# A change to a kernel

A Trainium2 kernel in raw Bass. Each change is traced through the code before it is run; then its result is given, and at the end why.

## The inputs

From the reference program:

~~~python
kernel_name = 'mk_lm_tower_d1_tok_ids256_r4_54f523'
~~~

The reference program's inputs, by name, type and shape:

~~~text
x: int32 [32, 512]
L0_tok_ple_table: float32 [32000, 512]
L0_attn_Wq: float32 [64, 64]
L0_attn_bq: float32 [64]
L0_attn_Wk: float32 [64, 64]
L0_attn_bk: float32 [64]
L0_attn_Wv: float32 [64, 64]
L0_attn_bv: float32 [64]
L0_attn_Wg: float32 [64, 192]
L0_attn_bg: float32 [192]
L0_attn_input_bias: float32 [64]
L0_attn_norm_scale: float32 [64]
L0_ffn_ln1_w: float32 [64]
L0_ffn_ln2_w: float32 [64]
L0_ffn_wq: float32 [64, 64]
L0_ffn_wk: float32 [32, 64]
L0_ffn_wv: float32 [32, 64]
L0_ffn_wo: float32 [64, 64]
L0_ffn_router_w: float32 [8, 64]
L0_ffn_w1: float32 [8, 170, 64]
L0_ffn_w2: float32 [8, 64, 170]
L0_ffn_w3: float32 [8, 170, 64]
~~~

## The kernel

This version passes the check below. Parts that the changes do not touch are left out, as marked.

~~~python
import numpy as np
import concourse.bass as bass
from concourse import mybir
from concourse.alu_op_type import AluOpType as ALU
from contextlib import ExitStack
B, T, D = 32, 512, 64
P = 128
NP = B // 2
NT = T // P
G = 2 * NT
VOCAB, HIDDEN, LAYER = 32000, 512, 3
L = 64
NC = T // L
NH, NKV, HD = 4, 2, 16
NE, HID = 8, 170
# ... lines 16 to 19 left out
PIECES = 3
def tower(nc, a):
    f32, bf16, i32 = mybir.dt.float32, mybir.dt.bfloat16, mybir.dt.int32
    ACT, AX = mybir.ActivationFunctionType, mybir.AxisListType.X
    pe, act, dve, pool, sp = nc.tensor, nc.scalar, nc.vector, nc.gpsimd, nc.sync
    ctx = ExitStack()
    def sb(name, shape, dt=f32):
        return ctx.enter_context(nc.sbuf_tensor(name, shape, dt))
    def dram(name, shape, dt):
        return nc.dram_tensor(name, shape, dt, kind="Internal").ap()
    with ctx:
# ... lines 31 to 33 left out
        chunkmask = sb("chunkmask", [P, P])
# ... lines 35 to 40 stand in the diff
        ibias = sb("ibias", [P, 1])
# ... lines 42 to 56 left out
        idxc = sb("idxc", [P, G], i32)
        x0 = sb("x0", [P, G, D])
        xr = sb("xr", [P, G, D])
        st = sb("st", [P, 8, G])
        xc = sb("xc", [P, G, D])
        xn = xc
        xsq = sb("xsq", [P, G, D])
# ... lines 64 to 69 left out
        mext = sb("mext", [P, T + 1])
# ... lines 71 to 73 left out
        uT = sb("uT", [P, T])
        ek = sb("ek", [P, T])
        wdec = sb("wdec", [P, T])
# ... lines 77 to 88 left out
        mt = sb("mt", [P, 24, G])
        h1 = sb("h1", [P, G, D])
        y0 = sb("y0", [P, G, D])
        hc = sb("hc", [P, G, D])
        ho = ht
        hn = sb("hn", [P, G, D])
# ... lines 95 to 100 left out
        qp = sb("qp", [P, PIECES, T], bf16)
        kp = sb("kp", [D, PIECES, T], bf16)
# ... lines 103 to 109 left out
        pr = sb("pr", [P, 2, NH, T])
# ... lines 111 to 117 stand in the diff
        xb = sb("xb", [P, 2, T], bf16)
        xres = sb("xres", [D, T])
        x2p = sb("x2p", [D, T], bf16)
        lg = sb("lg", [P, 15, G, NE])
        ls = sb("ls", [P, 12, G])
# ... lines 123 to 127 left out
        x2sq = xsq
        fl = pr[:, 0, 0:2, :].rearrange("p a t -> p (a t)").rearrange("p (g a d) -> p g a d", a=2, d=D)
# ... lines 130 to 140 left out
        qscr = dram("qscr", [PIECES * HD, 2 * NH, T], bf16)
# ... lines 142 to 153 stand in the diff
                    b0=[("hnT", 1)], b1=[("t1", 1)], b2=[("t2", 1)], b3=[("t1", 2)], b4=[("t2", 2)], b5=[("va", 1)],
                    b22=[("mrow", 1)], a32=[("yn", 1)], a33=[("yn", 2)], a34=[("ynT", 1)], a35=[("x2", 1), ("hx", 1)],
                    e0=[("xf", 1)], e1=[("xf", 2)], e2=[("lg", 1)], e3=[("wT", 1)], c23=[("ot", 1)])
        TENANTS = [step for step in ORDER if step in READ]
        NTH = {step: 1 + [t for t in TENANTS if t[0] == step[0]].index(step) for step in TENANTS}
        BANK, taken = {}, 0
        for step in TENANTS:
# ... lines 161 to 164 left out
        for step in ORDER:
# ... lines 166 to 173 left out
            if step == "b23":
                for bank in (0, 1, 5):
                    USERS[bank].append((step, [("pexp", 4 * 2 * NH)]))
# ... lines 177 to 191 stand in the diff
            pe_h1=2 * NJ, pe_g=2 * NJ, pe_h3=2 * NJ, pe_down=NJ)
        s = {name: ctx.enter_context(nc.semaphore(name)) for name in PER}
        loaded = ctx.enter_context(nc.semaphore("loaded"))
        cleared = ctx.enter_context(nc.semaphore("cleared"))
# ... lines 196 to 198 left out
        def upto(name, n, k=1):
            return n * PER[name] + k
        def full(name, n):
            return upto(name, n, PER[name])
        def later(n):
            return type(n) is not int or n > 0
# ... lines 205 to 207 left out
        def before(step, bank, it, stages):
# ... lines 209 to 212 left out
            else:
                last = active(it - 1) if type(it) is int else list(SKEW)
# ... lines 215 to 219 left out
        def run(program, engine):
# ... lines 221 to 224 left out
            for it in range(NP, NP + SKEW["c"]):
# ... lines 226 to 254 stand in the diff
        @block.sync
        def _(_e):
            for dst, name in ((ident, "ident"), (maskf, "maskf"), (chunkmask, "chunkmask"), (batchmask, "batchmask"),
# ... lines 258 to 261 left out
                sp.dma_start(dst if type(dst) is bass.AP else dst[(slice(None),) * len(dst.shape)], a[name]).then_inc(loaded, 16)
# ... lines 263 to 265 left out
            def program(it, stages):
# ... lines 267 to 273 stand in the diff
                        sp.wait_ge(s["p3"], upto("p3", n, 2))
                        sp.dma_start(kscr.rearrange("(p d) g t -> (d g) p t", p=PIECES),
                                     kp[:, :, :]).then_inc(s["qk_out"], 16)
                        sp.wait_ge(s["qk_out"], full("qk_out", n))
                        for dst, src, at, rows, frm in (
# ... lines 279 to 287 left out
                    if step == "c23":
                        sp.wait_ge(s["ot"], upto("ot", n))
                        for b in range(2):
                            dst = a["out"][bass.ds(n * 2 + b, 1), :, :].rearrange("o (i p) d -> p (o i) d", p=P)
                            src = ot[:, :, :].rearrange("p (i b) d -> p i b d", b=2)[:, :, b, :]
# ... lines 293 to 296 left out
        def _(_e):
            def mm(out, lhsT, rhs, start=True, stop=True, **k):
                return pe.matmul(out, lhsT, rhs, start=start, stop=stop, **k)
            def four(step, src):
                misc = banks[BANK[step]]
                for t in range(NT):
                    last = pe.transpose(misc[:, t * P:(t + 1) * P], src(t), ident[:, :])
                last.then_inc(s[PE_OF[step[0]]], 1)
# ... lines 305 to 311 stand in the diff
                pe.wait_ge(s["hh"], upto("hh", n, 2 * j + 2))
                for b in range(2):
                    last = mm(obank[D * b:D * b + D, :], w2[0:rows, j, :], hh[0:rows, j % 2, b, :],
                              start=j == 0, stop=j == NJ - 1)
                last.then_inc(s["pe_down"], 1)
            def pv(n, k):
# ... lines 318 to 322 left out
                for h in range(NH):
                    last = mm(ybank[32 * h:32 * h + 32, t * P:T], va[:, t, b * NKV + h // 2, :],
                              pr[:, k % 2, h, 0:T - t * P], start=t == 0, stop=t == NT - 1)
                last.then_inc(s["pe_pv"], 1)
            def program(it, stages):
                for step in [x for x in ORDER if x[0] in stages]:
# ... lines 329 to 334 left out
                    if step == "g4":
                        pe.wait_ge(s["xn"], upto("xn", n))
                        four(step, lambda t: xn[:, 2 * t:2 * t + 2, :].rearrange("p b d -> p (b d)"))
                    if c == "g" and 5 <= k <= 9:
# ... lines 339 to 345 stand in the diff
                        four(step, lambda t: kT[:, t * P:(t + 1) * P])
                    if step == "m1":
                        pe.wait_ge(s["uT"], upto("uT", n))
                        four(step, lambda t: uT[:, t * P:(t + 1) * P])
                    if step in ("m2", "m3"):
                        b = k - 2
                        for t in range(NT):
                            last = mm(misc[:, t * P:(t + 1) * P], kT[D * b:D * b + D, t * P:(t + 1) * P],
                                      qT[D * b:D * b + D, t * P:(t + 1) * P])
                        done(step, last)
                    if step in ("m4", "m5"):
# ... lines 357 to 360 left out
                        for q in range(NT - par):
                            last = mm(misc[:, q * P:(q + 1) * P], utok[L * par:L * par + L, q, :],
# ... lines 363 to 506 left out
        def _(_e):
            act.wait_ge(loaded, 16 * 25)
            def program(it, stages):
                for step in [x for x in ORDER if x[0] in stages]:
                    n = it - SKEW[step[0]]
                    misc = banks[BANK[step]] if step in BANK else None
                    c, k = step[0], int(step[1:])
# ... lines 514 to 521 stand in the diff
                    if step == "g5":
                        if later(n):
# ... lines 524 to 531 left out
                    if step == "g10":
                        act.wait_ge(s["gx"], full("gx", n))
                        act.activation(ab[:, :, :], mn[:, :, :], ACT.Abs).then_inc(s["gabs"], 1)
                        act.wait_ge(s["gabs"], upto("gabs", n))
# ... lines 536 to 551 stand in the diff
                        act.activation(xr[:, :, :], x0[:, :, :], ACT.Copy).then_inc(s["xres"], 1)
                    if step in ("m0", "m1"):
# ... lines 554 to 565 left out
                    if step == "m11":
                        act.wait_ge(s["pe_mem"], upto("pe_mem", n, NTH[step]))
                        act.activation(mt[:, 18, :], misc[:, 0:G], ACT.Abs).then_inc(s["dabs"], 1)
# ... lines 569 to 591 stand in the diff
                        if later(n):
                            act.wait_ge(s["pe_pv"], full("pe_pv", n - 1))
# ... lines 594 to 600 left out
                    if c == "b" and 23 <= k <= 30:
# ... lines 602 to 608 left out
                        for h in range(NH):
                            act.wait_ge(s["pe_st"], upto("pe_st", n, q * NH + h + 1))
                            act.activation(pr[:, q % 2, h, 0:T - t * P], ering[(q * NH + h) % 3][:, 0:T - t * P],
                                           ACT.Exp).then_inc(s["pexp"], 1)
                    if step == "b31":
                        act.wait_ge(s["pe_pv"], upto("pe_pv", n, 8))
                        act.activation(yT[:, 1, :], ybank[:, :], ACT.Copy).then_inc(s["yT"], 1)
# ... lines 616 to 626 stand in the diff
                            if later(n):
                                act.wait_ge(s["pe_h3"], full("pe_h3", n - 1))
                        act.activation(xf[:, k, :], misc[:, :], ACT.Copy, scale=ln2[:, 0:1]).then_inc(s["xf"], 1)
# ... lines 630 to 638 stand in the diff
                        act.wait_ge(s["pe_prep"], upto("pe_prep", n, NTH[step]))
                        act.activation(wT[0:PIECES * NE, :, :].rearrange("p b t -> p (b t)"),
                                       misc[:, :].bitcast(bf16)[0:PIECES * NE, :], ACT.Copy).then_inc(s["wT"], 1)
                    if step == "e4":
# ... lines 643 to 657 left out
        def _(_e):
# ... lines 659 to 661 left out
            def link(ins):
                nonlocal casts
                casts += 1
                ins.then_inc(cast, 1)
                dve.wait_ge(cast, casts)
# ... lines 667 to 678 left out
            for lo in range(0, NP * G, NP * G):
                fx, fn = mn[:, 0, 0:NP * G], mn[:, 2, 0:NP * G]
                link(dve.tensor_copy(out=fx, in_=idx[:, :]))
                link(ts(out=fn, in0=fx, scalar1=0.0, scalar2=float(VOCAB), op0=ALU.is_lt, op1=ALU.mult))
                link(tt(out=fx, in0=fx, in1=fn, op=ALU.add))
                link(ts(out=fx, in0=fx, scalar1=0.0, scalar2=float(VOCAB - 1), op0=ALU.max, op1=ALU.min))
# ... lines 685 to 691 stand in the diff
                    misc = banks[BANK[step]] if step in BANK else None
                    c, k = step[0], int(step[1:])
                    if step == "f1":
                        dve.wait_ge(s["x0"], full("x0", n))
                        dve.tensor_reduce(out=st[:, 6, :], in_=x0[:, :, :], axis=AX, op=ALU.add).then_inc(s["g_sum"], 1)
                        dve.wait_ge(s["g_sum"], upto("g_sum", n))
                        ts(out=st[:, 7, :], in0=st[:, 6, :], scalar1=-1.0 / D, scalar2=None,
                           op0=ALU.mult).then_inc(s["g_nm"], 1)
                        dve.wait_ge(s["g_nm"], upto("g_nm", n))
                        tt(out=xc[:, :, :], in0=x0[:, :, :], in1=bc(st[:, 7, :], D), op=ALU.add).then_inc(s["xc"], 1)
                    if step == "f2":
                        dve.wait_ge(s["xsq"], upto("xsq", n))
# ... lines 704 to 725 stand in the diff
                        dve.wait_ge(s["li"], upto("li", n))
                        dve.wait_ge(s["lf"], upto("lf", n))
                        lf = mn[:, 1, :]
                        dve.tensor_tensor_scan(out=mext[:, 1:T + 1], data0=lf, data1=li[:, :], initial=0.0, op0=ALU.add,
# ... lines 730 to 732 left out
                        tt(out=starts, in0=starts, in1=mext[:, 0:T].rearrange("p (c l) -> p c l", l=L)[:, :, 0],
                           op=ALU.add).then_inc(s["lfc"], 1)
                        dve.wait_ge(s["lfc"], upto("lfc", n))
                        dve.tensor_tensor_scan(out=gcum[:, :], data0=restart[:, :], data1=lf, initial=0.0,
                                               op0=ALU.mult, op1=ALU.add).then_inc(s["gcum"], 1)
                        dve.wait_ge(s["gcum"], upto("gcum", n))
# ... lines 739 to 745 stand in the diff
                            op1=ALU.mult).then_inc(s["uT"], 1)
# ... lines 747 to 752 stand in the diff
                                               op0=ALU.mult, op1=ALU.add).then_inc(s["nst"], 1)
                    if step in ("m2", "m3"):
# ... lines 755 to 777 left out
                    if step == "m12":
                        dve.wait_ge(s["dabs"], upto("dabs", n))
                        ts(out=mt[:, 18, :], in0=mt[:, 18, :], scalar1=1e-6, scalar2=None,
                           op0=ALU.max).then_inc(s["den"], 1)
                        dve.wait_ge(s["den"], upto("den", n))
# ... lines 783 to 801 stand in the diff
                        ts(out=mt[:, 20, :], in0=mt[:, 18, :], scalar1=-1.0 / D, scalar2=None,
# ... lines 803 to 828 stand in the diff
                        dve.wait_ge(s["pe_attn"], upto("pe_attn", n, NTH[step]))
                        if k in (1, 3):
                            if later(n):
                                dve.wait_ge(s["p2"], full("p2", n - 1))
# ... lines 833 to 836 left out
                    if c == "b" and 6 <= k <= 21:
                        b, t = (k - 6) // 2 // NT, (k - 6) // 2 % NT
                        for u in range((k - 6) * 2, (k - 6) * 2 + 2):
                            h = u % NH
                            dve.wait_ge(s["pe_s"], upto("pe_s", n, u + 1))
                            dve.tensor_reduce(out=nm[:, t, b * NH + h:b * NH + h + 1], in_=sring[u % 2][:, 0:(t + 1) * P],
                                              axis=AX, op=ALU.max, negate=True).then_inc(s["smax"], 1)
# ... lines 844 to 855 left out
                    if step in ("a32", "a33"):
# ... lines 857 to 863 left out
                        for t in range(NT):
                            r = slice(t * NH, (t + 1) * NH)
                            last = tt(out=yn[:, t, b, :, :], in0=y[:, r, 0:HD], in1=bc(rden[:, b, r], HD), op=ALU.mult)
                        last.then_inc(s["yn"], 1)
                    if step == "a35":
# ... lines 869 to 871 left out
                        tt(out=x2[:, :, :], in0=y, in1=y0b[:, :, :], op=ALU.add).then_inc(s["x2"], 1)
                        dve.wait_ge(s["hy"], upto("hy", n))
# ... lines 874 to 891 stand in the diff
                        tt(out=xa[D:P, k, :], in0=xf[D:P, k, :], in1=xb[D:P, k, :],
                           op=ALU.subtract).then_inc(s["xahi"], 1)
                    if step == "e2":
                        dve.wait_ge(s["pe_prep"], upto("pe_prep", n, NTH[step]))
# ... lines 896 to 913 stand in the diff
                        link(tt(out=x[3], in0=x[2], in1=bc(r[2], NE), op=ALU.mult))
                        most(3, x[3])
                        link(tt(out=x[4], in0=x[3], in1=bc(r[3], NE), op=ALU.is_equal))
                        link(tt(out=x[5], in0=x[4], in1=order, op=ALU.mult))
# ... lines 918 to 952 left out
                    if step == "c23":
                        dve.wait_ge(s["pe_moe"], upto("pe_moe", n, NTH[step]))
                        dve.wait_ge(s["hxc"], upto("hxc", n))
                        tt(out=ot[:, :, :].rearrange("p g d -> p (g d)"), in0=misc[:, :],
                           in1=ot[:, :, :].rearrange("p g d -> p (g d)"), op=ALU.add).then_inc(s["ot"], 1)
            run(program, dve)
        @block.gpsimd
        def _(_e):
# ... lines 961 to 967 stand in the diff
                pool.wait_ge(cleared, presets)
            pool.wait_ge(cast, CASTS)
            def program(it, stages):
                for step in [x for x in ORDER if x[0] in stages]:
                    n = it - SKEW[step[0]]
                    misc = banks[BANK[step]] if step in BANK else None
                    if step == "f0":
                        if later(n):
                            pool.wait_ge(s["x0"], full("x0", n - 1))
                        pool.tensor_copy(out=idxc[:, :], in_=idx[:, bass.ds(n * G, G)]).then_inc(s["idxc"], 1)
# ... lines 978 to 980 left out
                        if later(n):
                            pool.wait_ge(s["xc"], upto("xc", n - 1))
                        tt(out=pad[:, 0:1], in0=nscale[:, 0:1], in1=nscale[:, 0:1], op=ALU.mult)
                        for g in range(G):
# ... lines 985 to 991 stand in the diff
                        pool.wait_ge(s["qT"], upto("qT", n))
# ... lines 993 to 998 stand in the diff
                    if step == "m5":
                        pool.wait_ge(s["dlt"], full("dlt", n))
# ... lines 1001 to 1006 stand in the diff
                        pool.wait_ge(s["hos"], upto("hos", n))
                        if later(n):
                            pool.wait_ge(s["hy"], upto("hy", n - 1))
                        tt(out=h1[:, :, :], in0=ho[:, :, :], in1=xr[:, :, :], op=ALU.add).then_inc(s["h1"], 1)
# ... lines 1011 to 1043 stand in the diff
    def bd(w):
        z = np.zeros((2 * w.shape[0], 2 * w.shape[1]), np.float32)
        z[:w.shape[0], :w.shape[1]] = w
        z[w.shape[0]:, w.shape[1]:] = w
# ... lines 1048 to 1113 left out
~~~

## The check

Each version is built for the chip and then run in the instruction-level simulator with its race detector on. The run must end, and the outputs must be finite and agree with the reference within bounds. A version can fail by a data race, a semaphore race, a deadlock, NaN or inf, wrong values, a read of memory that it has not written, or a refusal by the build. The simulator fills memory that was never written with NaN and refuses most reads of bytes that still belong to an earlier tile.

## Change 1, to the kernel above

~~~diff
--- before.py
+++ after.py
@@ -35,6 +35,7 @@
         batchmask = sb("batchmask", [P, P])
         restart = sb("restart", [P, T])
         onesbd = sb("onesbd", [P, 2])
+        half3 = sb("half3", [P, 2 * G])
         rev = sb("rev", [P, NE])
         proj = sb("proj", [P, 6, P])
         bias = sb("bias", [P, 6])
@@ -111,7 +112,7 @@
         yT = sb("yT", [P, 2, T])
         rden = sb("rden", [P, 2, NT * NH])
         x2 = sb("x2", [P, G, D])
-        bt = sb("bt", [P, 8, G])
+        bt = sb("bt", [P, 7, G])
         hx = sb("hx", [P, G, D])
         xf = sb("xf", [P, 2, T])
         xa = sb("xa", [P, 2, T], bf16)
@@ -142,12 +143,12 @@
         kscr = dram("kscr", [PIECES * HD, 2 * NKV, T], bf16)
         mscr = dram("mscr", [PIECES, 2 * NH, T], bf16)
         SKEW = dict(f=0, g=1, m=2, b=3, a=4, e=4, c=5)
-        ORDER = ("b0 c0 m0 c1 b1 c2 b2 m1 c3 b3 a32 c4 b4 a33 m2 c5 m3 b5 c6 m4 a34 c7 m5 c8 a35 m6 c9 m7 c10 b6 m8 c11 "
-                 "b7 m9 c12 b8 m10 g4 c13 b9 m11 c14 b10 g5 c15 b11 g6 c16 b12 g7 c17 b13 g8 c18 b14 g9 c19 b15 c20 b16 "
-                 "c21 b17 c22 a36 b18 b19 m12 a37 c23 b20 b21 b22 m13 e0 e1 g10 m14 g11 e2 m15 b23 g12 f0 b24 m16 b25 "
-                 "e3 b26 m17 b27 e4 f1 b28 f2 b29 f3 b30 b31").split()
+        ORDER = ("b0 c0 m0 c1 b1 m1 c2 b2 a32 c3 b3 m2 c4 b4 a33 c5 b38 b5 m3 c6 b39 m4 c7 b40 m5 c8 b41 a34 c9 m6 a35 "
+                 "c10 m7 m8 c11 m9 a36 c12 b42 m10 a37 c13 m11 g4 c14 g5 b6 c15 g6 b7 c16 g7 b8 m12 c17 g8 b9 m13 c18 g9 b10 "
+                 "m14 c19 b11 g17 c20 b12 a38 m15 c21 b13 f0 c22 b14 m16 e0 b15 g10 e1 b16 c23 b17 e5 b18 e2 g11 b19 m17 "
+                 "e6 b20 e7 g12 b21 b22 e8 g13 g14 b23 g15 e3 b24 g16 b25 e4 b26 f1 b27 b28 f2 b29 b30 f3 b31").split()
         READ = dict(g4=[("xT", 1)], g5=[("qT", 1)], g6=[("kT", 1)], g7=[("gx", 1)], g8=[("gx", 2)], g9=[("gx", 3)],
-                    g12=[("uT", 1)],
+                    g15=[("uT", 1)],
                     m0=[("ktok", 1)], m1=[("utok", 1)], m2=[("atm", 1)], m3=[("atm", 2)], m4=[("dlt", 1)],
                     m5=[("dlt", 2)], m7=[("stT", 1)], m8=[("stT", 2)], m9=[("hgT", 1)], m10=[("ht", 1)],
                     m11=[("dabs", 1)],
@@ -177,15 +178,15 @@
             if step == "b24":
                 USERS[2].append((step, [("yT", 2)]))
         PER = dict(
-            idxc=1, x0=16 * G, xres=1, g_sum=1, g_nm=1, xc=1, xsq=1, g_var=1, g_dve=4, g_act=2, xn=1,
+            idxc=1, x0=16 * G, xres=1, g_sum=1, g_nm=1, xc=1, xsq=1, g_var=1, g_v=1, g_bits=1, g_half=1, g_guess=1, g_newton=12, xn=1,
             xT=1, qT=1, kT=1, gx=3, gabs=1, gexp=1, gln=1, lsi=1, lf=1, lso=1, si=1, so=1, li=1, mscan=1, lfc=1,
             gcum=1, aw=1, ae=1, wexp=1, eexp=1, uT=1, ek=1, wdec=1, nst=1, wqx=1, prod=1, hw=1,
             ktok=1, utok=1, atm=2, dlt=2, dltw=1, state=NC - 2, stT=2, hgT=1, ht=1, dabs=1, den=1, rd=1, hsq=1, hsum=1, rd2=1,
-            hms=1, mh_dve=4, mh_act=2, hf=1, ho=1, hos=1, h1=1, m_sum=1, m_nm=1, hc=1, hsq2=1, m_var=1, ml_dve=4,
-            ml_act=2, m_a=1, m_b=1, mr_dve=4, mr_act=2, rr=1, hn=1, y0=1,
+            hms=1, mh_v=1, mh_bits=1, mh_half=1, mh_guess=1, mh_newton=12, hf=1, ho=1, hos=1, h1=1, m_sum=1, m_nm=1, hc=1, hsq2=1, m_var=1, ml_v=1, mr_v=1,
+            ml_bits=1, ml_half=1, ml_guess=1, ml_newton=12, hn=1, y0=1,
             hy=1, y0b=1, hnT=1, t1=2, t2=2, qr=2, p1=2, r1=2, p2=2, p3=2, qk_out=32, qk_in=16 * 7, va=1, smax=4 * 2 * NH,
             mp=5, mrow=1, m_out=16, m_in=16, pexp=4 * 2 * NH, yT=2, rden=2, yn=2, ynT=1, x2=1, hx=1, x2sq=1, b_var=1,
-            b_dve=4, b_act=2, fl=1,
+            b_v=1, b_bits=1, b_half=1, b_guess=1, b_newton=12, fl=1,
             xf=2, cast1=4, xahi=2, cres=2, cast2=2, xblo=2, hxc=1, lg=1, r_dve=21, r_act=1, wp=5, wT=1,
             silu=2 * NJ, gated=2 * NJ, hh=2 * NJ, moT=1, ot=1, out=32,
             pe_gate=7, pe_mem=11, pe_attn=7, pe_tail=4, pe_prep=4, pe_moe=1, pe_s=4 * 2 * NH, pe_st=4 * 2 * NH, pe_pv=8,
@@ -226,29 +227,33 @@
                 program(it, active(it))
         def bc(t, n):
             return t.unsqueeze(2).to_broadcast([t.shape[0], t.shape[1], n])
-        def rsqrt_arg(site, n, tiny, src, scale, eps):
-            dve.tensor_scalar(out=tiny[0], in0=src, scalar1=scale, scalar2=eps, op0=ALU.mult,
-                              op1=ALU.add).then_inc(s[site + "_dve"], 1)
-        def rsqrt_table(site, n, tiny):
-            act.wait_ge(s[site + "_dve"], upto(site + "_dve", n, 1))
-            act.activation(tiny[1], tiny[0], ACT.Ln).then_inc(s[site + "_act"], 1)
-            act.wait_ge(s[site + "_act"], upto(site + "_act", n, 1))
-            act.activation(tiny[2], tiny[1], ACT.Exp, scale=-0.5).then_inc(s[site + "_act"], 1)
-        def rsqrt_step(site, n, tiny):
-            dve.wait_ge(s[site + "_act"], upto(site + "_act", n, 2))
-            dve.tensor_tensor(out=tiny[3], in0=tiny[2], in1=tiny[2], op=ALU.mult).then_inc(s[site + "_dve"], 1)
-            dve.wait_ge(s[site + "_dve"], upto(site + "_dve", n, 2))
-            dve.scalar_tensor_tensor(out=tiny[4], in0=tiny[3], scalar=-0.5, in1=tiny[0], op0=ALU.mult,
-                                     op1=ALU.mult).then_inc(s[site + "_dve"], 1)
-            dve.wait_ge(s[site + "_dve"], upto(site + "_dve", n, 3))
-            dve.scalar_tensor_tensor(out=tiny[5], in0=tiny[4], scalar=1.5, in1=tiny[2], op0=ALU.add,
-                                     op1=ALU.mult).then_inc(s[site + "_dve"], 1)
-            dve.wait_ge(s[site + "_dve"], upto(site + "_dve", n, 4))
-        g_tiny = [st[:, r, :] for r in range(6)]
-        mh_tiny = [mt[:, r, :] for r in range(0, 6)]
-        ml_tiny = [mt[:, r, :] for r in range(6, 12)]
-        mr_tiny = [mt[:, r, :] for r in range(12, 18)]
-        b_tiny = [bt[:, r, :] for r in range(6)]
+        def rsqrt_guess(site, n, tiny):
+            dve.tensor_scalar(out=tiny[2].bitcast(i32), in0=tiny[0].bitcast(i32), scalar1=1, scalar2=None,
+                              op0=ALU.arith_shift_right).then_inc(s[site + "_bits"], 1)
+            dve.tensor_scalar(out=tiny[1], in0=tiny[0], scalar1=-0.5, scalar2=None,
+                              op0=ALU.mult).then_inc(s[site + "_half"], 1)
+            dve.wait_ge(s[site + "_bits"], upto(site + "_bits", n))
+            dve.tensor_scalar(out=tiny[4].bitcast(i32), in0=tiny[2].bitcast(i32), scalar1=-1.0,
+                              scalar2=float(0x5F3759DF), op0=ALU.mult, op1=ALU.add).then_inc(s[site + "_guess"], 1)
+        def newton(site, n, tiny):
+            name = site + "_newton"
+            pool.wait_ge(s[site + "_half"], upto(site + "_half", n))
+            pool.wait_ge(s[site + "_guess"], upto(site + "_guess", n))
+            for r in range(3):
+                if r:
+                    pool.wait_ge(s[name], upto(name, n, 4 * r))
+                pool.tensor_tensor(out=tiny[2], in0=tiny[4], in1=tiny[4], op=ALU.mult).then_inc(s[name], 1)
+                pool.wait_ge(s[name], upto(name, n, 4 * r + 1))
+                pool.tensor_tensor(out=tiny[3], in0=tiny[2], in1=tiny[1], op=ALU.mult).then_inc(s[name], 1)
+                pool.wait_ge(s[name], upto(name, n, 4 * r + 2))
+                pool.tensor_tensor(out=tiny[2], in0=tiny[3], in1=half3[:, 0:tiny[3].shape[1]],
+                                   op=ALU.add).then_inc(s[name], 1)
+                pool.wait_ge(s[name], upto(name, n, 4 * r + 3))
+                pool.tensor_tensor(out=tiny[4], in0=tiny[4], in1=tiny[2], op=ALU.mult).then_inc(s[name], 1)
+        g_tiny = [st[:, r, :] for r in range(5)]
+        mh_tiny = [mt[:, r, :] for r in range(5)]
+        ml_tiny = [mt[:, 5 + 2 * r:7 + 2 * r, :].rearrange("p a g -> p (a g)") for r in range(5)]
+        b_tiny = [bt[:, r, :] for r in range(5)]
         wend = wexp[:, :].rearrange("p (c l) -> p c l", l=L)[:, :, L - 1]
         UNITS = [(b, t, h) for b in range(2) for t in range(NT) for h in range(NH)]
         block = ctx.enter_context(nc.Block())
@@ -267,7 +272,7 @@
                 for step in [x for x in ORDER if x[0] in stages]:
                     n = it - SKEW[step[0]]
                     misc = banks[BANK[step]] if step in BANK else None
-                    if step == "b5":
+                    if step == "b41":
                         sp.wait_ge(s["p3"], upto("p3", n, 1))
                         sp.dma_start(qscr.rearrange("(p d) g t -> (d g) p t", p=PIECES),
                                      qp[:, :, :]).then_inc(s["qk_out"], 16)
@@ -305,7 +310,7 @@
             def done(step, last):
                 last.then_inc(s[PE_OF[step[0]]], 1)
             pe.wait_ge(loaded, 16 * 25)
-            pe.wait_ge(cleared, 8)
+            pe.wait_ge(cleared, 9)
             pe.wait_ge(cast, CASTS)
             def down(n, j):
                 rows = min(P, F - j * P)
@@ -339,7 +344,7 @@
                         if k == 5:
                             pe.wait_ge(s["xT"], upto("xT", n))
                         done(step, mm(misc[:, :], proj[:, (0, 1, 3, 4, 5)[k - 5], :], xT[:, :]))
-                    if step == "g12":
+                    if step == "g15":
                         done(step, mm(misc[:, :], proj[:, 2, :], xT[:, :]))
                     if step == "m0":
                         pe.wait_ge(s["kT"], upto("kT", n))
@@ -514,8 +519,6 @@
                     if step == "f1":
                         act.wait_ge(s["xc"], upto("xc", n))
                         act.activation(xsq[:, :, :], xc[:, :, :], ACT.Square).then_inc(s["xsq"], 1)
-                    if step == "f2":
-                        rsqrt_table("g", n, g_tiny)
                     if step == "g4":
                         act.wait_ge(s["pe_gate"], upto("pe_gate", n, NTH[step]))
                         act.activation(xT[:, :], misc[:, :], ACT.Copy).then_inc(s["xT"], 1)
@@ -536,16 +539,17 @@
                         act.activation(ab[:, :, :], ab[:, :, :], ACT.Exp, scale=-1.0).then_inc(s["gexp"], 1)
                         act.wait_ge(s["gexp"], upto("gexp", n))
                         act.activation(ab[:, :, :], ab[:, :, :], ACT.Ln, bias=1.0).then_inc(s["gln"], 1)
+                    if step == "g12":
                         act.wait_ge(s["lsi"], upto("lsi", n))
                         act.activation(li[:, :], mn[:, 0, :], ACT.Exp).then_inc(s["si"], 1)
                         act.wait_ge(s["lso"], upto("lso", n))
                         act.activation(ab[:, 2, :], mn[:, 2, :], ACT.Exp).then_inc(s["so"], 1)
-                    if step == "g11":
+                    if step == "g14":
                         act.wait_ge(s["aw"], upto("aw", n))
                         act.activation(wexp[:, :], mn[:, 0, :], ACT.Exp).then_inc(s["wexp"], 1)
                         act.wait_ge(s["ae"], upto("ae", n))
                         act.activation(eexp[:, :], mn[:, 2, :], ACT.Exp).then_inc(s["eexp"], 1)
-                    if step == "g12":
+                    if step == "g17":
                         act.wait_ge(s["x0"], full("x0", n))
                         if later(n):
                             act.wait_ge(s["h1"], upto("h1", n - 1))
@@ -569,23 +573,20 @@
                     if step == "m12":
                         act.wait_ge(s["ht"], upto("ht", n))
                         act.activation(hsq[:, :, :], ht[:, :, :], ACT.Square).then_inc(s["hsq"], 1)
-                        rsqrt_table("mh", n, mh_tiny)
-                    if step == "m14":
+                    if step == "m15":
                         act.wait_ge(s["hc"], upto("hc", n))
                         act.activation(hsq[:, :, :], hc[:, :, :], ACT.Square).then_inc(s["hsq2"], 1)
-                    if step == "m15":
-                        rsqrt_table("ml", n, ml_tiny)
-                    if step == "m16":
-                        rsqrt_table("mr", n, mr_tiny)
                     if step == "b0":
                         act.wait_ge(s["pe_attn"], upto("pe_attn", n, NTH[step]))
                         act.activation(hnT[:, :], misc[:, :], ACT.Copy, scale=ln1[:, 0:1]).then_inc(s["hnT"], 1)
-                    if step in ("b2", "b4"):
-                        x, rows, dst = (0, P, qp) if step == "b2" else (1, D, kp)
+                    if step in ("b38", "b39"):
+                        x, rows, dst = (0, P, qp) if step == "b38" else (1, D, kp)
                         if later(n):
                             act.wait_ge(s["qk_out"], full("qk_out", n - 1))
                         act.wait_ge(s["qr"], upto("qr", n, x + 1))
                         act.activation(dst[0:rows, 0, :], qr[0:rows, x, :], ACT.Copy).then_inc(s["p1"], 1)
+                    if step in ("b40", "b41"):
+                        x, rows, dst = (0, P, qp) if step == "b40" else (1, D, kp)
                         act.wait_ge(s["r1"], upto("r1", n, x + 1))
                         act.activation(dst[0:rows, 1, :], t1[0:rows, x, :], ACT.Copy).then_inc(s["p2"], 1)
                     if step == "b5":
@@ -616,11 +617,9 @@
                     if step == "a34":
                         act.wait_ge(s["pe_tail"], upto("pe_tail", n, NTH[step]))
                         act.activation(ynT[:, :], misc[:, :], ACT.Copy).then_inc(s["ynT"], 1)
-                    if step == "a35":
+                    if step == "a36":
                         act.wait_ge(s["x2"], upto("x2", n))
                         act.activation(x2sq[:, :, :], x2[:, :, :], ACT.Square).then_inc(s["x2sq"], 1)
-                    if step == "a36":
-                        rsqrt_table("b", n, b_tiny)
                     if step in ("e0", "e1"):
                         act.wait_ge(s["pe_prep"], upto("pe_prep", n, NTH[step]))
                         if k == 0:
@@ -630,9 +629,11 @@
                         act.wait_ge(s["xf"], upto("xf", n, k + 1))
                         act.activation(xa[0:D, k, :], xf[0:D, k, :], ACT.Copy).then_inc(s["cast1"], 1)
                         act.activation(xb[D:P, k, :], xf[D:P, k, :], ACT.Copy).then_inc(s["cast1"], 1)
+                    if step in ("e5", "e6"):
+                        k = k - 5
                         act.wait_ge(s["cres"], upto("cres", n, k + 1))
                         act.activation(x2p[:, :], xres[:, :], ACT.Copy).then_inc(s["cast2"], 1)
-                    if step == "e2":
+                    if step == "e7":
                         act.wait_ge(s["r_dve"], upto("r_dve", n, 2))
                         act.activation(lg[:, 2, :, :], lg[:, 1, :, :], ACT.Exp).then_inc(s["r_act"], 1)
                     if step == "e3":
@@ -685,7 +686,7 @@
                 link(ts(out=fx, in0=fx, scalar1=float(HIDDEN // D), scalar2=float(LAYER), op0=ALU.mult, op1=ALU.add))
                 link(dve.tensor_copy(out=idx[:, :], in_=fx))
             assert casts == CASTS, casts
-            dve.wait_ge(cleared, 8)
+            dve.wait_ge(cleared, 9)
             def program(it, stages):
                 for step in [x for x in ORDER if x[0] in stages]:
                     n = it - SKEW[step[0]]
@@ -704,22 +705,25 @@
                         dve.tensor_reduce(out=st[:, 6, :], in_=xsq[:, :, :], axis=AX,
                                           op=ALU.add).then_inc(s["g_var"], 1)
                         dve.wait_ge(s["g_var"], upto("g_var", n))
-                        rsqrt_arg("g", n, g_tiny, st[:, 6, :], 1.0 / D, 1e-5)
+                        ts(out=g_tiny[0], in0=st[:, 6, :], scalar1=1.0 / D, scalar2=1e-5, op0=ALU.mult,
+                           op1=ALU.add).then_inc(s["g_v"], 1)
+                        dve.wait_ge(s["g_v"], upto("g_v", n))
+                        rsqrt_guess("g", n, g_tiny)
                     if step == "f3":
-                        rsqrt_step("g", n, g_tiny)
-                        tt(out=xn[:, :, :], in0=xc[:, :, :], in1=bc(g_tiny[5], D), op=ALU.mult).then_inc(s["xn"], 1)
+                        dve.wait_ge(s["g_newton"], full("g_newton", n))
+                        tt(out=xn[:, :, :], in0=xc[:, :, :], in1=bc(g_tiny[4], D), op=ALU.mult).then_inc(s["xn"], 1)
                     if step == "g6":
                         dve.wait_ge(s["pe_gate"], upto("pe_gate", n, NTH[step]))
                         if later(n):
                             dve.wait_ge(s["hgT"], upto("hgT", n - 1))
                         ts(out=kT[:, :], in0=misc[:, :], scalar1=bias[:, 1:2], scalar2=D ** -0.5, op0=ALU.add,
                            op1=ALU.mult).then_inc(s["kT"], 1)
-                    if step == "g10":
+                    if step == "g11":
                         dve.wait_ge(s["gln"], upto("gln", n))
                         for q, name in enumerate(("lsi", "lf", "lso")):
                             stt(out=mn[:, q, :], in0=mn[:, q, :], scalar=0.0, in1=ab[:, q, :], op0=ALU.min,
                                 op1=ALU.subtract).then_inc(s[name], 1)
-                    if step == "g11":
+                    if step == "g13":
                         dve.wait_ge(s["si"], upto("si", n))
                         ts(out=li[:, :], in0=li[:, :], scalar1=20.0, scalar2=-10.0, op0=ALU.mult,
                            op1=ALU.add).then_inc(s["li"], 1)
@@ -739,7 +743,7 @@
                         dve.wait_ge(s["so"], upto("so", n))
                         tt(out=mn[:, 0, :], in0=gcum[:, :], in1=mext[:, 1:T + 1], op=ALU.subtract).then_inc(s["aw"], 1)
                         tt(out=mn[:, 2, :], in0=li[:, :], in1=gcum[:, :], op=ALU.subtract).then_inc(s["ae"], 1)
-                    if step == "g12":
+                    if step == "g15":
                         dve.wait_ge(s["pe_gate"], upto("pe_gate", n, NTH[step]))
                         dve.wait_ge(s["eexp"], upto("eexp", n))
                         stt(out=uT[:, :], in0=misc[:, :], scalar=bias[:, 2:3], in1=eexp[:, :], op0=ALU.add,
@@ -747,6 +751,7 @@
                         dve.wait_ge(s["wexp"], upto("wexp", n))
                         wd = wdec[:, :].rearrange("p (c l) -> p c l", l=L)[:, 1:NC, 0]
                         dve.tensor_copy(out=wd, in_=wend[:, 0:NC - 1]).then_inc(s["wdec"], 1)
+                    if step == "g16":
                         dve.wait_ge(s["wdec"], upto("wdec", n))
                         dve.wait_ge(s["ek"], upto("ek", n))
                         dve.tensor_tensor_scan(out=nst[:, :], data0=wdec[:, :], data1=ek[:, :], initial=0.0,
@@ -783,19 +788,24 @@
                         dve.reciprocal(out=mt[:, 19, :], in_=mt[:, 18, :]).then_inc(s["rd"], 1)
                         dve.wait_ge(s["rd"], upto("rd", n))
                         tt(out=mt[:, 20, :], in0=mt[:, 19, :], in1=mt[:, 19, :], op=ALU.mult).then_inc(s["rd2"], 1)
+                    if step == "m13":
+                        dve.wait_ge(s["rd2"], upto("rd2", n))
                         dve.wait_ge(s["hsq"], upto("hsq", n))
                         dve.tensor_reduce(out=mt[:, 21, :], in_=hsq[:, :, :], axis=AX, op=ALU.add).then_inc(s["hsum"], 1)
                         dve.wait_ge(s["hsum"], upto("hsum", n))
                         stt(out=mt[:, 22, :], in0=mt[:, 21, :], scalar=1.0 / D, in1=mt[:, 20, :], op0=ALU.mult,
                             op1=ALU.mult).then_inc(s["hms"], 1)
                         dve.wait_ge(s["hms"], upto("hms", n))
-                        rsqrt_arg("mh", n, mh_tiny, mt[:, 22, :], 1.0, 1e-8)
-                    if step == "m13":
-                        rsqrt_step("mh", n, mh_tiny)
-                        tt(out=mt[:, 23, :], in0=mt[:, 19, :], in1=mh_tiny[5], op=ALU.mult).then_inc(s["hf"], 1)
+                        ts(out=mh_tiny[0], in0=mt[:, 22, :], scalar1=1e-8, scalar2=None,
+                           op0=ALU.add).then_inc(s["mh_v"], 1)
+                        dve.wait_ge(s["mh_v"], upto("mh_v", n))
+                        rsqrt_guess("mh", n, mh_tiny)
+                    if step == "m14":
+                        dve.wait_ge(s["mh_newton"], full("mh_newton", n))
+                        tt(out=mt[:, 23, :], in0=mt[:, 19, :], in1=mh_tiny[4], op=ALU.mult).then_inc(s["hf"], 1)
                         dve.wait_ge(s["hf"], upto("hf", n))
                         tt(out=ho[:, :, :], in0=ht[:, :, :], in1=bc(mt[:, 23, :], D), op=ALU.mult).then_inc(s["ho"], 1)
-                    if step == "m14":
+                    if step == "m15":
                         dve.wait_ge(s["h1"], upto("h1", n))
                         dve.tensor_reduce(out=mt[:, 18, :], in_=h1[:, :, :], axis=AX, op=ALU.add).then_inc(s["m_sum"], 1)
                         dve.wait_ge(s["m_sum"], upto("m_sum", n))
@@ -803,26 +813,23 @@
                            op0=ALU.mult).then_inc(s["m_nm"], 1)
                         dve.wait_ge(s["m_nm"], upto("m_nm", n))
                         tt(out=hc[:, :, :], in0=h1[:, :, :], in1=bc(mt[:, 20, :], D), op=ALU.add).then_inc(s["hc"], 1)
-                    if step == "m15":
+                    if step == "m16":
                         dve.wait_ge(s["hsq2"], upto("hsq2", n))
                         dve.tensor_reduce(out=mt[:, 21, :], in_=hsq[:, :, :], axis=AX, op=ALU.add).then_inc(s["m_var"], 1)
                         dve.wait_ge(s["m_var"], upto("m_var", n))
-                        rsqrt_arg("ml", n, ml_tiny, mt[:, 21, :], 1.0 / D, 1e-5)
-                    if step == "m16":
-                        rsqrt_step("ml", n, ml_tiny)
-                        stt(out=mt[:, 22, :], in0=mt[:, 21, :], scalar=1.0 / D, in1=ml_tiny[5], op0=ALU.mult,
-                            op1=ALU.mult).then_inc(s["m_a"], 1)
-                        dve.wait_ge(s["m_a"], upto("m_a", n))
-                        tt(out=mt[:, 23, :], in0=mt[:, 22, :], in1=ml_tiny[5], op=ALU.mult).then_inc(s["m_b"], 1)
-                        dve.wait_ge(s["m_b"], upto("m_b", n))
-                        rsqrt_arg("mr", n, mr_tiny, mt[:, 23, :], 1.0, 1e-6)
+                        ts(out=ml_tiny[0][:, 0:G], in0=mt[:, 21, :], scalar1=1.0 / D, scalar2=1e-5, op0=ALU.mult,
+                           op1=ALU.add).then_inc(s["ml_v"], 1)
+                        ts(out=ml_tiny[0][:, G:2 * G], in0=mt[:, 21, :], scalar1=(1.0 + 1e-6) / D, scalar2=1e-11,
+                           op0=ALU.mult, op1=ALU.add).then_inc(s["mr_v"], 1)
+                        dve.wait_ge(s["ml_v"], upto("ml_v", n))
+                        dve.wait_ge(s["mr_v"], upto("mr_v", n))
+                        rsqrt_guess("ml", n, ml_tiny)
                     if step == "m17":
-                        rsqrt_step("mr", n, mr_tiny)
-                        tt(out=mt[:, 19, :], in0=ml_tiny[5], in1=mr_tiny[5], op=ALU.mult).then_inc(s["rr"], 1)
-                        dve.wait_ge(s["rr"], upto("rr", n))
+                        dve.wait_ge(s["ml_newton"], full("ml_newton", n))
                         if later(n):
                             dve.wait_ge(s["hnT"], upto("hnT", n - 1))
-                        tt(out=hn[:, :, :], in0=hc[:, :, :], in1=bc(mt[:, 19, :], D), op=ALU.mult).then_inc(s["hn"], 1)
+                        tt(out=hn[:, :, :], in0=hc[:, :, :], in1=bc(ml_tiny[4][:, G:2 * G], D),
+                           op=ALU.mult).then_inc(s["hn"], 1)
                     if c == "b" and 1 <= k <= 4:
                         x, rows, tab = (0, P, ropeq) if k < 3 else (1, D, ropek)
                         dst = t1 if k % 2 else t2
@@ -874,18 +881,21 @@
                         if later(n):
                             dve.wait_ge(s["hxc"], upto("hxc", n - 1))
                         tt(out=hx[:, :, :], in0=y, in1=hy[:, :, :], op=ALU.add).then_inc(s["hx"], 1)
-                    if step == "a36":
+                    if step == "a37":
                         dve.wait_ge(s["x2sq"], upto("x2sq", n))
-                        dve.tensor_reduce(out=bt[:, 6, :], in_=x2sq[:, :, :], axis=AX,
+                        dve.tensor_reduce(out=bt[:, 5, :], in_=x2sq[:, :, :], axis=AX,
                                           op=ALU.add).then_inc(s["b_var"], 1)
                         dve.wait_ge(s["b_var"], upto("b_var", n))
-                        rsqrt_arg("b", n, b_tiny, bt[:, 6, :], 1.0 / D, 1e-6)
-                    if step == "a37":
-                        rsqrt_step("b", n, b_tiny)
+                        ts(out=b_tiny[0], in0=bt[:, 5, :], scalar1=1.0 / D, scalar2=1e-6, op0=ALU.mult,
+                           op1=ALU.add).then_inc(s["b_v"], 1)
+                        dve.wait_ge(s["b_v"], upto("b_v", n))
+                        rsqrt_guess("b", n, b_tiny)
+                    if step == "a38":
+                        dve.wait_ge(s["b_newton"], full("b_newton", n))
                         if later(n):
                             dve.wait_ge(s["xf"], full("xf", n - 1))
                         for q in range(2):
-                            last = tt(out=fl[:, :, q, :], in0=x2[:, :, :], in1=bc(b_tiny[5], D), op=ALU.mult)
+                            last = tt(out=fl[:, :, q, :], in0=x2[:, :, :], in1=bc(b_tiny[4], D), op=ALU.mult)
                         last.then_inc(s["fl"], 1)
                     if step in ("e0", "e1"):
                         dve.wait_ge(s["cast1"], upto("cast1", n, 2 * k + 2))
@@ -896,18 +906,21 @@
                         dve.tensor_copy(out=lg[:, 0, :, :].rearrange("p g e -> p (g e)"),
                                         in_=misc[:, 0:G * NE]).then_inc(s["lg"], 1)
                         dve.wait_ge(s["lg"], upto("lg", n))
-                        done = 0
+                    if step in ("e2", "e8"):
+                        done = 0 if step == "e2" else 2
                         def link(ins):
                             nonlocal done
                             done += 1
                             ins.then_inc(s["r_dve"], 1)
                             dve.wait_ge(s["r_dve"], upto("r_dve", n, done))
+                        def most(q, src):
+                            link(dve.tensor_reduce(out=r[q], in_=src, axis=AX, op=ALU.max))
                         x, r = [lg[:, q, :, :] for q in range(15)], [ls[:, q, :] for q in range(12)]
                         order = rev[:, :].unsqueeze(1).to_broadcast([P, G, NE])
-                        def most(q, src):
-                            link(dve.tensor_reduce(out=r[q], in_=src, axis=AX, op=ALU.max))
+                    if step == "e2":
                         most(0, x[0])
                         link(tt(out=x[1], in0=x[0], in1=bc(r[0], NE), op=ALU.subtract))
+                    if step == "e8":
                         dve.wait_ge(s["r_act"], upto("r_act", n))
                         link(dve.tensor_reduce(out=r[1], in_=x[2], axis=AX, op=ALU.add))
                         link(dve.reciprocal(out=r[2], in_=r[1]))
@@ -961,7 +974,7 @@
             tt = pool.tensor_tensor
             presets = 0
             for ap, v in ((qs[96:P, :, :], 0.0), (ks[96:P, :, :], 0.0), (va[:, :, :, :], 0.0), (wT[:, :, :], 0.0),
-                          (wdec[:, :], 1.0), (mext[:, 0:1], 0.0),
+                          (wdec[:, :], 1.0), (mext[:, 0:1], 0.0), (half3[:, :], 1.5),
                           (ks[96:96 + PIECES, :, :], 1.0), (va[:, :, :, HD:HD + 1], 1.0)):
                 presets += 1
                 pool.memset(ap, v).then_inc(cleared, 1)
@@ -985,7 +998,9 @@
                             pool.indirect_dma_start(
                                 out=x0[:, g, :], out_offset=None, in_=a["table"],
                                 in_offset=bass.IndirectOffsetOnAxis(ap=idxc[:, g:g + 1], axis=0)).then_inc(s["x0"], 16)
-                    if step == "g12":
+                    if step == "f2":
+                        newton("g", n, g_tiny)
+                    if step == "g15":
                         pool.wait_ge(s["eexp"], upto("eexp", n))
                         pool.wait_ge(s["kT"], upto("kT", n))
                         tt(out=ek[:, :], in0=eexp[:, :], in1=kT[:, :], op=ALU.mult).then_inc(s["ek"], 1)
@@ -993,6 +1008,7 @@
                         tt(out=wqx[:, :], in0=wexp[:, :], in1=qT[:, :], op=ALU.mult).then_inc(s["wqx"], 1)
                         pool.wait_ge(s["so"], upto("so", n))
                         tt(out=hw[:, :], in0=wexp[:, :], in1=ab[:, 2, :], op=ALU.mult).then_inc(s["hw"], 1)
+                    if step == "g16":
                         pool.wait_ge(s["wqx"], upto("wqx", n))
                         pool.wait_ge(s["nst"], upto("nst", n))
                         tt(out=prod[:, :], in0=nst[:, :], in1=wqx[:, :], op=ALU.mult).then_inc(s["prod"], 1)
@@ -1001,6 +1017,12 @@
                         tt(out=dlt[:, 0:NC - 1, :], in0=dlt[:, 0:NC - 1, :], in1=bc(wend[:, 0:NC - 1], P),
                            op=ALU.mult).then_inc(s["dltw"], 1)
                     if step == "m13":
+                        newton("mh", n, mh_tiny)
+                    if step == "m16":
+                        newton("ml", n, ml_tiny)
+                    if step == "a37":
+                        newton("b", n, b_tiny)
+                    if step == "m14":
                         pool.wait_ge(s["ho"], upto("ho", n))
                         tt(out=ho[:, :, :], in0=ho[:, :, :], in1=nscale[:, :].unsqueeze(1).to_broadcast([P, G, D]),
                            op=ALU.mult).then_inc(s["hos"], 1)
@@ -1011,33 +1033,44 @@
                     if step == "m17":
                         if later(n):
                             pool.wait_ge(s["y0b"], upto("y0b", n - 1))
-                        pool.wait_ge(s["hn"], upto("hn", n))
-                        tt(out=y0[:, :, :], in0=hc[:, :, :], in1=bc(ml_tiny[5], D), op=ALU.mult).then_inc(s["y0"], 1)
-                    if step == "b5":
+                        pool.wait_ge(s["hc"], upto("hc", n))
+                        pool.wait_ge(s["ml_newton"], full("ml_newton", n))
+                        tt(out=y0[:, :, :], in0=hc[:, :, :], in1=bc(ml_tiny[4][:, 0:G], D), op=ALU.mult).then_inc(s["y0"], 1)
+                    if step == "b42":
                         pool.wait_ge(s["y0"], upto("y0", n))
                         if later(n):
                             pool.wait_ge(s["hx"], upto("hx", n - 1))
                         tt(out=hy[:, :, :], in0=h1[:, :, :], in1=y0[:, :, :], op=ALU.add).then_inc(s["hy"], 1)
                         pool.tensor_copy(out=y0b[:, :, :], in_=y0[:, :, :]).then_inc(s["y0b"], 1)
                     if step in ("b2", "b4"):
-                        x, rows, dst = (0, P, qp) if step == "b2" else (1, D, kp)
+                        x, rows = (0, P) if step == "b2" else (1, D)
                         pool.wait_ge(s["t2"], upto("t2", n, x + 1))
                         tt(out=qr[0:rows, x, :], in0=t1[0:rows, x, :], in1=t2[0:rows, x, :],
                            op=ALU.add).then_inc(s["qr"], 1)
+                    if step in ("b38", "b39"):
+                        x, rows, dst = (0, P, qp) if step == "b38" else (1, D, kp)
                         pool.wait_ge(s["p1"], upto("p1", n, x + 1))
                         tt(out=t1[0:rows, x, :], in0=qr[0:rows, x, :], in1=dst[0:rows, 0, :],
                            op=ALU.subtract).then_inc(s["r1"], 1)
+                    if step in ("b40", "b41"):
+                        x, rows, dst = (0, P, qp) if step == "b40" else (1, D, kp)
                         pool.wait_ge(s["p2"], upto("p2", n, x + 1))
                         tt(out=dst[0:rows, 2, :], in0=t1[0:rows, x, :], in1=dst[0:rows, 1, :],
                            op=ALU.subtract).then_inc(s["p3"], 1)
-                    if step in ("e0", "e1"):
-                        k = int(step[1:])
-                        if k or later(n):
-                            pool.wait_ge(s["xblo"], upto("xblo", n, k))
-                        pool.wait_ge(s["cast1"], upto("cast1", n, 2 * k + 1))
-                        tt(out=xres[:, :], in0=xf[0:D, k, :], in1=xa[0:D, k, :], op=ALU.subtract).then_inc(s["cres"], 1)
+                    if step == "e0":
+                        if later(n):
+                            pool.wait_ge(s["xblo"], full("xblo", n - 1))
+                        pool.wait_ge(s["cast1"], upto("cast1", n, 1))
+                        tt(out=xres[:, :], in0=xf[0:D, 0, :], in1=xa[0:D, 0, :], op=ALU.subtract).then_inc(s["cres"], 1)
+                    if step in ("e5", "e6"):
+                        k = int(step[1:]) - 5
                         pool.wait_ge(s["cast2"], upto("cast2", n, k + 1))
                         tt(out=xb[0:D, k, :], in0=xres[:, :], in1=x2p[:, :], op=ALU.subtract).then_inc(s["xblo"], 1)
+                        if k == 0:
+                            pool.wait_ge(s["xblo"], upto("xblo", n, 1))
+                            pool.wait_ge(s["cast1"], upto("cast1", n, 3))
+                            tt(out=xres[:, :], in0=xf[0:D, 1, :], in1=xa[0:D, 1, :],
+                               op=ALU.subtract).then_inc(s["cres"], 1)
             run(program, pool)
     return nc
 def _host(x):
~~~

### Trace

1. Hunks in order.
 - New `half3` [P, 2G] (64 B per partition); `bt` loses a row (32 B).
 - `ORDER` is re-dealt with new steps b38–b42, g13–g17, a38, e5–e8. `READ` key g12 becomes g15.
 - `PER` swaps `_dve`/`_act` pairs for `_v/_bits/_half/_guess/_newton`.
 - Ln/Exp rsqrt becomes a DVE bit guess plus three Pool Newton rounds, with new tiny rows.
 - SP's qk block moves b5→b41. `cleared` waits go 8→9. PE's g12 becomes g15.
 - ACT, DVE and Pool steps are split and renumbered. `ml`/`mr` are merged over 16 columns. Pool's y0 drops its `hn` wait. Part of the `e0/e1` xres work moves to e5/e6.

2. Space and semaphores. SBUF grows by 64−32 = 32 B, too little to sum. Semaphores: g, mh and b each gain 3; ml/mr lose 7 and gain 6, so +8. Adding the printed `PER` rows gives about 143, plus `loaded`, `cleared`, `cast` and `setup`: under the 256 on the core, of which some are reserved.

3. Presets. The loop now has 9 entries, including `(half3[:, :], 1.5)`. PE and DVE wait for 9, and Pool waits on `presets` after each memset. Newton's first read of `half3` follows that wait.

4. Is the guess legal and right? `tiny[0].bitcast(i32)` shifts a positive float's bits right by 1. The next op computes 0x5F3759DF − i in fp32 and writes int32. The Trainium skill says VectorE computes in fp32, exact for integers only below 2^24, so near 1.6e9 the result is off by at most about 64 units. That is a relative error near 1e-5 in a guess already about 3% off, and Newton absorbs it. Integer and arithmetic ops are in separate instructions, so no mixed mode is needed.

5. Newton: tiny[2]=y², tiny[3]=y²·(−0.5v), tiny[2]=that+1.5, tiny[4]=y·that. Three rounds take 3% to about 2e-3, 5e-6, then fp32 rounding. Increments: rounds 0, 1, 2 give 4, 8, 12; waits inside are 4r+1..4r+3 and 4r at the round's start; `full` is 12. `half3[:, 0:8]` or `[:, 0:16]` matches both widths. All operands are SBUF, legal on Pool.

6. Tiny hazards. Pool's first write to tiny[2] follows the wait on `_guess`, whose instruction read tiny[2]; `tiny[1]` is covered by `_half`. In the next trip DVE rewrites tiny[0..2] only after waiting `full(newton, n)` at f3/m14/m17/a38. Row overlap? mh uses 0–4; ml uses 5–14; others use 18–23. `bt` uses 0–5 of 7, `st` 0–4 plus 6 and 7. No overlap.

7. Algebra of the merge. Old: hc·r1·rsqrt(v·r1²+1e-6), with r1²=1/(v+1e-5). The product under the root is v+1e-6·v+1e-11. New: `scalar1=(1.0 + 1e-6) / D, scalar2=1e-11`. They are equal. y0 uses columns 0:G, hn uses G:2G, matching the two writes.

8. The dropped `hn` wait: can ml_tiny[4] or hc be overwritten while Pool's y0 still reads? DVE's m15 for n+1 waits `h1`(n+1). Pool's h1(n+1) waits `hy`(n), and hy(n) waits `y0`(n). So hc and then tiny[4] are rewritten after y0(n). y0's own inputs are covered by `hc` and `ml_newton`.

9. Does that chain stall? hy(n) is b42 at trip n+3, h1(n+1) is m14 at trip n+3; ORDER puts b42 before m14. hy(n) waits `hx`(n−1), which is a35 at trip n+3, also earlier. `y0b`(n−1) for m17 of trip n+2 is b42 of that trip, earlier again.

10. m chain: DVE m13 guess → Pool m13 → DVE m14 `ho` → Pool m14 `h1` → DVE m15 `hc` → ACT m15 → DVE m16 → Pool m16 → m17. Each source is earlier in ORDER, or at the same step on another engine. `rd2` is now waited at m13, so the split loses no wait.

11. Rope split. Pool b2/b4 give qr; ACT b38/b39 give p1, Pool r1; ACT b40/b41 give p2, Pool p3; SP at b41 waits p3 = 1 then 2. b6 comes after b41 in ORDER. t1's next-trip overwrite waits `p2`, while Pool's p3 reads t1: are they ordered? SP waits both p3 counts before loading; the loads feed the scores whose `pe_s` DVE waits in b6–b21, before the next b1. PE's `qk_in` wait is not printed.

12. Router. Pool e0 waits `xblo` of n−1 and cast1 1, giving cres 1; ACT e5 gives cast2 1; Pool e5 gives xblo 1, then waits xblo 1 and cast1 3 (ACT e1, earlier), giving cres 2; ACT e6 overwrites x2p only after cres 2, hence after xb's read; Pool e6 gives xblo 2. PE's e2 wait is not printed. Pool between e5 and e6 has only m17, which needs `hc` and Pool's own newton; ACT e6 needs only cres 2. Neither depends on PE's e2, so no cycle.

13. DVE links: e2 does 2, ACT e7 waits r_dve 2, e8 restarts at `done = 2` and waits `r_act`. ORDER has e2, e7, e8, e3. The 21 total is preserved by the split.

14. Aliases. `fl` lies in `pr[:, 0]`. It is written at a38, after x2, which depends on the previous trip's last yT. ACT waits `pe_prep` at e0 and e1, then writes pr at b23, after both transposes. `x2sq = xsq`: ACT f1 waits `xc`, produced after DVE a37's reduce was waited on by `b_var`. Closed.

15. g order. `g17` copies xr after m14's `h1`(n−1) and before f0. g10→g11→g12→g13→g14→g15→g16 each follow the source. g6 still follows m9's `hgT`. ACT e0 now precedes c23 and waits `pe_h3` of n−1; whether all h3 matmuls are issued by c22 is left out, though 22 units fit c0–c21.

16. PSUM waits and NTH are derived from ORDER; tenant order within each stage is unchanged (g4..g9,g15; e0..e3). Only g15 and e3 fall after b23, as g12 and e3 did. The bank choice lines are left out.

17. No printed line shows a fault. The riskiest access is Pool reading `ml_tiny[4]` for y0 without the old `hn` wait; `pool.wait_ge(s["hy"], upto("hy", n - 1))` before h1 closes the overwrite. Remaining risk is the re-dealt ORDER meeting unprinted bank waits. The forecast is a pass.

Verdict before the run: it passes the check (chance of passing: 77 in 100).

### Result

The version passed the check.

## Why change 1 passed

A near version failed with a data race:

~~~text
RaceCondition: Single-core race (core 0)
READ(mt) without proper synchronization with prior op WRITE(mt) which is Pool instruction #99, but this READ is only synchronized with Pool instructions through #98.
Prior Instruction I-10617 :  PL TensorTensor wait:S[ml_newton]>=11 out=[dt.float32@mt_set+104:[[192, 128], [1, 16]]] in=[dt.float32@mt_set+104:[[192, 128], [1, 16]], dt.float32@mt_set+72:[[192, 128], [1, 16]]] op=AluOpType.mult  update:S[ml_newton]++1
Current Instruction I-10618 :  PL TensorTensor out=[dt.float32@y0_set:[[512, 128], [1, 512]]] in=[dt.float32@hc_set:[[512, 128], [1, 512]], dt.float32@mt_set+104:[[192, 128], [1, 8], [0, 64]]] op=AluOpType.mult  update:S[y0]++1
~~~

From that version to this one (the hunks that bear on the fault; 2 others are left out):

~~~diff
--- before.py
+++ after.py
@@ -1034,6 +1034,8 @@
                         if later(n):
                             pool.wait_ge(s["y0b"], upto("y0b", n - 1))
+                        pool.wait_ge(s["hc"], upto("hc", n))
+                        pool.wait_ge(s["ml_newton"], full("ml_newton", n))
                         tt(out=y0[:, :, :], in0=hc[:, :, :], in1=bc(ml_tiny[4][:, 0:G], D), op=ALU.mult).then_inc(s["y0"], 1)
-                    if step == "b5":
+                    if step == "b42":
                         pool.wait_ge(s["y0"], upto("y0", n))
                         if later(n):
~~~

The easiest place to break is Pool's y0 at m17. Before change 1, `ml_tiny[5]` was written by DVE, and `pool.wait_ge(s["hn"], upto("hn", n))` covered Pool's read. Now Pool itself writes `ml_tiny[4]` in `newton`. The last of its 12 instructions, a multiply, increments `ml_newton` to 12, but inside `newton` nothing waits for 12; the last wait there is 11. `pool.wait_ge(s["ml_newton"], full("ml_newton", n))` orders y0's read behind that multiply.

The near version lacks this wait. Its I-10617 waits `S[ml_newton]>=11` and writes 16 columns from `mt_set+104`, the start of row 13 (13·8), which is all of `ml_tiny[4]`. I-10618 reads the first 8 of them and counts as synchronized only through Pool #98, while the writer is #99.

The deciding rule comes from the message: issue order on Pool does not order a read behind an earlier Pool write. The Trainium skill's GPSIMD page demands a wait where a different Q7 core wrote the partitions. Both instructions here span 128 partitions, so each core would read its own, and the checker is stricter than that page. Harm on a chip is not run.

The other newton results go to DVE, which waits `full` for g, mh and b at f3, m14 and a38, and for ml at m17.

The trace in hindsight. The forecast was right. Step 8 decided it with "y0's own inputs are covered by `hc` and `ml_newton`", though in one clause; steps 8 and 17 gave their weight to the later overwrite, closed through `hy`, while the near run failed on the read after write.

Step 4 is false at "off by at most about 64 units". The constant rounds by 33; where the result's bits reach 2^30 (v below about 0.25) the shifted word rounds by up to 16 and the sum by up to 64, so 113 is possible; relative error stays near 1e-5.

The counts of 143 semaphores and a net +8 recount correctly. Steps 11, 12, 15 and 16 leaned on left-out lines (`qk_in`, PE's e2 wait, the h3 units, bank choice). The pass settles those for the simulator only.

To carry over. When a computation moves onto the engine that also consumes its result, check that the consumer waits for the last increment of the chain, since waits inside the chain cover only its earlier instructions.
